# A change to a kernel

A Trainium2 kernel in raw Bass. Each change is traced through the code before it is run; then its result is given, and at the end why.

## The inputs

The reference program's inputs, by name, type and shape:

~~~text
x: float32 [6250, 256]
src: int32 [100000]
dst: int32 [100000]
edge_attr_3: float32 [100000, 3]
edge_type_8: int32 [100000]
L0_gnn_W1: float32 [256, 259]
L0_gnn_b1: float32 [256]
L0_gnn_W2: float32 [256, 512]
L1_gnn_weight: float32 [8, 256, 256]
L1_gnn_bias: float32 [256]
L2_gnn_W: float32 [256, 256]
L2_gnn_att_src: float32 [8, 32]
L2_gnn_att_dst: float32 [8, 32]
L2_gnn_bias: float32 [256]
L2_gnn_gamma: float32 [256]
L2_gnn_beta: float32 [256]
L3_gnn_W: float32 [256, 256]
L3_gnn_b: float32 [256]
~~~

## The kernel

This version passes the check below. Parts that the changes do not touch are left out, as marked.

~~~python
from contextlib import ExitStack
import numpy as np
import concourse.bass as bass
from concourse import mybir
F32 = mybir.dt.float32
BF16 = mybir.dt.bfloat16
I32 = mybir.dt.int32
ALU = mybir.AluOpType
ACT = mybir.ActivationFunctionType
AX = mybir.AxisListType
P = 128
D = 256
HEADS, DH = 8, 32
# ... lines 14 to 17 left out
U = 16
REC = 8
PLACE = 7
AW = D + HEADS
# ... lines 22 to 43 left out
    def count(self, t, back=0):
        c = self.size * t[0] + t[1] + 1 - back
        return None if isinstance(c, int) and c <= 0 else c
# ... lines 47 to 74 left out
def wait_count(eng, sem, count):
    if count is not None and not (isinstance(count, int) and count <= 0):
        eng.wait_ge(sem, count)
class Places:
    def __init__(self, eng, values, ring, back, max_val, least=0):
        self.eng, self.ring, self.back, self.max_val, self.least = eng, ring, back, max_val, least
# ... lines 81 to 116 left out
def constants(nc, c, ctx):
# ... lines 118 to 121 left out
    c.ident = sb("ident", [P, P], F32)
# ... lines 123 to 127 left out
    c.before, c.upto = sb("before", [P, P], F32), sb("upto", [P, P], F32)
# ... lines 129 to 132 left out
    with ExitStack() as st:
        sem = lambda name: nc.alloc_semaphore(name)
# ... lines 135 to 137 left out
        def _(pool):
# ... lines 139 to 143 left out
            nc.gpsimd.memset(c.ident[:, :], 0.0).then_inc(made, 1)
# ... lines 145 to 155 left out
            for m in (c.ident, c.ident_bf):
# ... lines 157 to 180 left out
def list_stage(nc, c, edges, other=None, first=0, end=0):
    sh = c.sh
    NB, ND, COLS, NT = sh.NB, sh.ND, sh.COLS, sh.NT
# ... lines 184 to 188 left out
    with ExitStack() as st:
        sb = lambda name, shape, dt=F32: st.enter_context(nc.sbuf_tensor(f"{name}_{kind}", shape, dt))
        sem = lambda name: nc.alloc_semaphore(f"{name}_{kind}")
# ... lines 192 to 255 left out
        def _(dve):
# ... lines 257 to 288 left out
            else:
                nc.vector.tensor_copy(rec_i[:, :, 2], dst_i[:, :])
                link(nc.vector.tensor_scalar(rec_i[:, :, 0], third[:, :], sh.N, None, ALU.mult))
                link(nc.vector.tensor_tensor(rec_i[:, :, 0], rec_i[:, :, 0], dst_i[:, :], ALU.add))
            dve.wait_ge(counted, NB)
            link(nc.vector.tensor_tensor_scan(incl[0:NB, :], allone[0:NB, :], psT[0:NB, 0:COLS], 0.0, ALU.mult, ALU.add))
            nc.vector.tensor_copy(nb[0:NB, :], incl[0:NB, COLS - 1:COLS]).then_inc(ranked, 1)
            if by_dst:
# ... lines 297 to 301 left out
                nc.vector.scalar_tensor_tensor(over[0:NB, :], nt[0:NB, :], float(-P), nb[0:NB, :],
                                               ALU.mult, ALU.add).then_inc(tiled, 1)
# ... lines 304 to 316 left out
            if by_dst:
# ... lines 318 to 321 left out
                for k, (a, z) in enumerate(halves):
                    nc.vector.tensor_scalar(c.tile_base[:, a:z], ps[1 + k][:, 0:z - a], float(P), None, ALU.mult)
                    nc.vector.tensor_scalar(late[:, ahead + a:ahead + z], ps[1 + k][0:1, 0:z - a], float(XW), None, ALU.mult)
                    nc.vector.tensor_scalar(node[:, ahead_node + a:ahead_node + z], ps[1 + k][32:33, 0:z - a], float(2 * HEADS), None, ALU.mult)
                    link(nc.vector.scalar_tensor_tensor(off_f[:, a:z], tile_no[:, a:z], float(P), ps[3 + k][:, 0:z - a],
                                                        ALU.mult, ALU.add))
# ... lines 328 to 332 left out
        def _(pe):
# ... lines 334 to 344 left out
            if by_dst:
# ... lines 346 to 348 left out
                for k, (a, z) in enumerate(halves):
                    nc.tensor.matmul(ps[1 + k][:, 0:z - a], c.ones[0:NB, :], past[0:NB, a:z], start=True, stop=True).then_inc(summed, 1)
                    nc.tensor.matmul(ps[3 + k][:, 0:z - a], over[0:NB, 0:1].to_broadcast([NB, P]), past[0:NB, a:z],
                                     start=True, stop=True).then_inc(summed, 1)
def place_stage(nc, c, edges):
# ... lines 354 to 356 left out
    with ExitStack() as st:
        sb = lambda name, shape, dt=F32: st.enter_context(nc.sbuf_tensor(f"{name}_{kind}", shape, dt))
        sem = lambda name: nc.alloc_semaphore(f"{name}_{kind}")
# ... lines 360 to 387 left out
        def _(pe):
            for d in range(NB):
                wait_count(pe, raised, d - 3)
                ps = psG[d % 4]
                for a, z in col_halves:
                    nc.tensor.matmul(ps[:, a:z], c.digit_of[0:64 + NB, d:d + 1].to_broadcast([64 + NB, P]),
# ... lines 394 to 434 left out
def edge_pass(nc, c, kind, table, width, index_word, mode):
    sh = c.sh
    NT = sh.NT
    base_f, off_i = c.tile_base, c.tile_off
    rec_d = c.rec_dst
    ring = Ring(NT, U)
    lag = LAG[mode]
    nm = f"{mode}_{index_word}_{kind}"
    cols = {"attend": AW, "max": 0}[mode]
    with ExitStack() as st:
        sb = lambda name, shape, dt: st.enter_context(nc.sbuf_tensor(f"{name}_{nm}", shape, dt))
        pt = lambda name, shape=(P, 512): st.enter_context(nc.psum_tensor(f"{name}_{nm}", list(shape), F32))
        sem = lambda name: nc.alloc_semaphore(f"{name}_{nm}")
        rec = sb("recs", [P, U, REC], F32)
        rec_i = rec[:, :, :].bitcast(I32)
        got = sb("got", [P, U, HEADS if mode == "max" else AW], F32)
        hot = sb("hot", [P, U, P], BF16 if mode == "max" else F32)
        rel = sb("rel", [P, 2, 4], F32)
        rels = sem("rels")
        hot_on_act = mode == "attend"
        gap = sb("gap", [P, 2, 4, P], F32) if hot_on_act else None
        gaps = sem("gaps")
        rec_in = [sem(f"rec_in{s}") for s in range(U)]
        row_in = [sem(f"row_in{s}") for s in range(U)]
        hots, sums, added, start = sem("hots"), sem("sums"), sem("added"), sem("start")
        cleared = sem("cleared")
        if mode == "attend":
            hotT = sb("hotT", [P, 4, P], F32)
            z = sb("z", [P, 2, 2, HEADS], F32)
            msg = sb("msg", [P, 8, AW], F32)
# ... lines 465 to 470 stand in the diff
        if mode == "max":
            out_of = sb("out_of", [P, 4, P], BF16)
            diag = sb("diag", [P, 4, HEADS, P], BF16)
            ident4 = sb("ident4", [P, 4, P], BF16)
            top = sb("top", [P, 4, HEADS], F32)
# ... lines 476 to 483 stand in the diff
            n = fours(t) - back
            return None if isinstance(n, int) and n <= 0 else n
        def pair(t):
            return U // 2 * t[0] + t[1] // 2
        def pairs_done(t, back):
            n = pair(t) + 1 - back
            return None if isinstance(n, int) and n <= 0 else n
        block = st.enter_context(nc.Block())
        @block.sync
        def _(sp):
            if mode == "attend":
                sp.dma_start(beta[:, :], row(c.beta_in, D)).then_inc(beta_in, 16)
            gate = Gate(sp, c.passed["sp"])
            offs = Places(nc.sync, off_i, ring, 0, sh.EP - P)
            def step(i, u):
# ... lines 499 to 511 left out
        def _(pool):
# ... lines 513 to 515 left out
            def step(i, u):
                t = ring.at(i, u)
                free = msgs if mode == "attend" else sums
# ... lines 519 to 528 left out
        def _(dve):
# ... lines 530 to 535 left out
            def add(i, u, back):
# ... lines 537 to 545 left out
                wait_count(dve, added, ring.count(t, 1))
                if mode == "max":
# ... lines 548 to 552 left out
                    nc.vector.tensor_tensor(here, here, top[:, k, :], ALU.max).then_inc(added, 1)
                else:
                    here = c.acc[:, :, :].rearrange("p b w -> p (b w)")[:, bass.ds(place, cols)]
                    nc.vector.tensor_tensor(here, here, psS[t[1] % banks][:, 0:cols], ALU.add).then_inc(added, 1)
# ... lines 557 to 565 left out
                    here, base = base, here
                nc.vector.tensor_tensor(rel[:, u // 4 % 2, :], here, base, ALU.subtract).then_inc(rels, 1)
            def one_hot(i, u):
                t = ring.at(i, u)
                if hot_on_act or t is None or u % 4:
                    return
                dve.wait_ge(rels, fours(t))
                iota = c.iota_bf if mode == "max" else c.iota
                nc.vector.tensor_tensor(hot[:, u:u + 4, :], iota[:, :].unsqueeze(1).to_broadcast([P, 4, P]),
                                        rel[:, u // 4 % 2, :].unsqueeze(2).to_broadcast([P, 4, P]), ALU.is_equal).then_inc(hots, 1)
            if mode == "attend":
                def step(i, u):
                    begin(i, u)
                    scores = ring.at(i, u, 6)
                    if scores is not None and not scores[1] % 2:
                        scores = None
                    if scores is not None:
                        k, q = scores[1] // 2 % 2, 3 * pair(scores)
                        n = psN[k][:, 0:4 * HEADS].rearrange("p (t w) -> p t w", t=2)
                        for s_ in (scores[1] - 1, scores[1]):
                            dve.wait_ge(row_in[s_], 16 * (scores[0] + 1))
                        dve.wait_ge(nodes, ring.count(scores))
                        wait_count(dve, ws, pairs_done(scores, 2))
                        nc.vector.tensor_tensor(z[:, k, :, :], n[:, :, 0:HEADS], got[:, scores[1] - 1:scores[1] + 1, D:AW],
                                                ALU.add).then_inc(zchain, 1)
                    if (t := ring.at(i, u, 10)) is not None:
                        dve.wait_ge(ws, pair(t) + 1)
# ... lines 593 to 599 stand in the diff
                                                       ALU.mult, ALU.max).then_inc(zchain, 1)
                    add(i, u, lag)
                    if scores is not None:
                        dve.wait_ge(zchain, q + 2)
                        nc.vector.scalar_tensor_tensor(z[:, k, :, :], z[:, k, :, :], c.peak[:, 0:1], n[:, :, HEADS:2 * HEADS],
                                                       ALU.subtract, ALU.subtract).then_inc(zchain, 1)
                    one_hot(i, u)
                    if isinstance(i, int) and i == 0 and u < sh.NB // OWN:
                        here = c.acc[:, OWN * u:OWN * (u + 1), 0:D].rearrange("p b (h d) -> p b h d", d=DH)
                        nc.vector.tensor_tensor(here, here, c.own[:, OWN * u:OWN * (u + 1), :].unsqueeze(3).to_broadcast(
                            [P, OWN, HEADS, DH]), ALU.mult).then_inc(cleared, 1)
                    if isinstance(i, int) and (i, u) == (0, sh.NB // OWN):
                        nc.vector.tensor_copy(c.acc[:, 0:sh.NB, D:AW], c.own[:, :, :])
                        nc.vector.memset(c.acc[:, sh.NB, :], 0.0).then_inc(cleared, 1)
                def beside(i, u):
# ... lines 615 to 623 left out
            else:
                def step(i, u):
                    begin(i, u)
                    one_hot(i, u)
                    if (t := ring.at(i, u)) is not None:
# ... lines 629 to 631 left out
                        nc.vector.tensor_scalar(out_of[:, k, :], hot[:, u, :], -1.0, BIG, ALU.add, ALU.mult).then_inc(outs_, 1)
                    if (t := ring.at(i, u, 3)) is not None:
# ... lines 634 to 636 left out
                        for h in range(HEADS // 2):
                            last = nc.vector.tensor_scalar(diag[:, k, h, :], c.ident_bf[:, :], got[:, t[1], h:h + 1], None, ALU.mult)
# ... lines 639 to 645 left out
        def _(act):
            def one_hot(i, u):
                if (t := ring.at(i, u)) is not None and u % 4 == 0:
                    act.wait_ge(rels, fours(t))
                    wait_count(act, hots, fours_before(t, 2))
                    for k in range(4):
                        last = nc.scalar.activation(gap[:, u // 4 % 2, k, :], c.iota[:, :], ACT.Abs, bias=rel[:, u // 4 % 2, k:k + 1])
                    last.then_inc(gaps, 1)
                if (t := ring.at(i, u, 1)) is not None and t[1] % 4 == 0:
                    act.wait_ge(gaps, fours(t))
                    wait_count(act, sums, ring.count((t[0], t[1] + 3), U))
                    nc.scalar.activation(hot[:, t[1]:t[1] + 4, :], gap[:, t[1] // 4 % 2, :, :], ACT.Relu,
                                         bias=c.ones[:, 0:1], scale=-1.0).then_inc(hots, 1)
            if mode == "attend":
                def step(i, u):
                    one_hot(i, u)
                    if (t := ring.at(i, u, 7)) is not None and t[1] % 2:
# ... lines 663 to 668 stand in the diff
                        wait_count(act, nodes, ring.count(t, 4))
                        nc.scalar.copy(hotT[:, t[1] % 4, :], psF[t[1] % 2][:, 0:P]).then_inc(hotTs, 1)
                def beside(i, u):
                    if u == 4:
                        wait_count(act, joined, 2 * i)
                        nc.scalar.activation(h[:, 0, :], c.x[:, bass.ds(i, 1), :].rearrange("p a d -> p (a d)"), ACT.Relu,
                                             bias=c.nbias[:, bass.ds(i, 1)], scale=c.rstd[:, bass.ds(i, 1)]).then_inc(hs, 1)
                ring.run_beside(act, step, beside, sh.NB, 7)
            elif mode == "max":
                def step(i, u):
                    if (t := ring.at(i, u, 3)) is not None:
                        k = t[1] % 4
                        act.wait_ge(row_in[t[1]], 16 * (t[0] + 1))
                        wait_count(act, sums, ring.count(t, 4))
                        for h in range(HEADS // 2, HEADS):
                            last = nc.scalar.activation(diag[:, k, h, :], c.ident_bf[:, :], ACT.Copy, scale=got[:, t[1], h:h + 1])
                        last.then_inc(diag_a, 1)
                ring.run(act, step, lag=3)
        @block.tensor
        def _(pe):
            def gather_sum(i, u, back, rows, ready):
                t = ring.at(i, u, back)
                if t is None:
# ... lines 692 to 698 stand in the diff
                def step(i, u):
                    if u == 0:
                        places.load(i)
                    gather_sum(i, u, 11, lambda t: msg[:, t[1] % 8, :],
                               lambda t: [(msgs, ring.count(t))])
                    if (t := ring.at(i, u, NODE_LAG)) is not None:
                        place = places.of(u)
                        pe.wait_ge(hotTs, ring.count(t))
                        done = pairs_done(t, 2)
                        wait_count(pe, zchain, None if done is None else 3 * done)
                        nc.tensor.matmul(psN[t[1] // 2 % 2][:, 2 * HEADS * (t[1] % 2):2 * HEADS * (t[1] % 2 + 1)],
                                         hotT[:, t[1] % 4, :],
                                         c.node[:, :, :].rearrange("p b w -> p (b w)")[:, bass.ds(place, 2 * HEADS)],
                                         start=True, stop=True).then_inc(nodes, 1)
                    if (t := ring.at(i, u)) is not None:
                        pe.wait_ge(hots, fours(t))
                        wait_count(pe, hotTs, ring.count(t, 2))
                        nc.tensor.transpose(psF[u % 2][:, 0:P], hot[:, u, :], c.ident[:, :]).then_inc(turned, 1)
                ring.run(pe, step, lag=11)
            else:
                def step(i, u):
                    if (t := ring.at(i, u, 4)) is not None:
                        k = t[1] % 4
                        ps = psM[k]
                        pe.wait_ge(outs_, ring.count(t))
                        wait_count(pe, tops, ring.count(t, 4))
                        pe.wait_ge(diag_v, ring.count(t))
                        pe.wait_ge(diag_a, ring.count(t))
                        for half in range(2):
                            o = ps[:, 512 * half:512 * half + 512]
                            nc.tensor.matmul(o, out_of[:, k, :], ident4[:, :, :], start=True, stop=False)
                            last = nc.tensor.matmul(o, hot[:, t[1], :], diag[:, k, 4 * half:4 * half + 4, :], start=False, stop=True)
                        last.then_inc(sums, 1)
                ring.run(pe, step, lag=4)
class PairTables:
    def __init__(self, nc, c, kind, st, shared):
        sb = lambda name, shape, dt=F32: st.enter_context(nc.sbuf_tensor(f"{name}_of_{kind}", shape, dt))
        sem = lambda name: nc.alloc_semaphore(f"{name}_of_{kind}")
# ... lines 737 to 747 left out
    def dve(self, dve):
# ... lines 749 to 751 left out
        base_f, table, done = c.pair_base[self.kind], c.pair_table[self.kind], c.done[self.kind]
# ... lines 753 to 770 left out
        link(nc.vector.scalar_tensor_tensor(self.cut[0:NB, :], nb[0:NB, :], 0.0, self.low[0:NB, :], ALU.is_gt, ALU.mult))
# ... lines 772 to 779 left out
        for k, (a, z) in enumerate(self.halves):
            bucket, cuts, ends = self.ps[k][:, 0:z - a], self.ps[2 + k][:, 0:z - a], self.ps[4 + k][:, 0:z - a]
            nc.vector.tensor_scalar(base_f[:, a:z], bucket, float(P), None, ALU.mult)
            nc.vector.tensor_scalar(table[0:1, ahead + a:ahead + z], bucket[0:1, :], float(XW), None, ALU.mult)
            nc.vector.scalar_tensor_tensor(done[:, a:z], ends[0:1, :], 1.0, self.tile_no[0:1, a:z], ALU.add, ALU.add)
            link(nc.vector.tensor_tensor(self.at[:, a:z], self.tile_no[:, a:z], cuts, ALU.subtract))
        nc.vector.tensor_scalar(self.at_i[64:65, :], self.at[64:65, :], most, None, ALU.min)
        nc.vector.tensor_scalar(table[32:33, EARLY:EARLY + NT], self.at[32:33, :], most, float(P), ALU.min, ALU.mult)
# ... lines 788 to 790 left out
        nc.vector.tensor_scalar(table[64:65, ahead_got:ahead_got + NT], self.at_i[64:65, :], float(AW), None,
                                ALU.mult).then_inc(self.told, 1)
    def tensor(self, pe, free):
# ... lines 794 to 801 left out
        for k, (a, z) in enumerate(self.halves):
            nc.tensor.matmul(self.ps[k][:, 0:z - a], c.ones[0:NB, :], self.past[0:NB, a:z], start=True, stop=True)
            nc.tensor.matmul(self.ps[2 + k][:, 0:z - a], self.cut[0:NB, 0:1].to_broadcast([NB, P]), self.past[0:NB, a:z],
                             start=True, stop=True)
            nc.tensor.matmul(self.ps[4 + k][:, 0:z - a], self.cut[0:NB, 0:1].to_broadcast([NB, P]), self.over[0:NB, a:z],
# ... lines 807 to 830 left out
def pair_pass(nc, c, kind, table, width, index_word, mode):
# ... lines 832 to 834 left out
    base_f, words, done = c.pair_base[kind], c.pair_table[kind], c.done[kind]
# ... lines 836 to 840 left out
    with ExitStack() as st:
        sb = lambda name, shape, dt: st.enter_context(nc.sbuf_tensor(f"{name}_{nm}", shape, dt))
        pt = lambda name, shape=(P, 512): st.enter_context(nc.psum_tensor(f"{name}_{nm}", list(shape), F32))
        sem = lambda name: nc.alloc_semaphore(f"{name}_{nm}")
        tile_rec = sb("tile_rec", [P, U, REC], F32)
        rec = sb("recs", [P, U, REC], F32)
        got = sb("got", [P, U, AW], F32)
        hot = sb("hot", [P, U, P], F32)
# ... lines 849 to 852 left out
        landed, rels, hots, sums, added, start, cleared = [
            sem(x) for x in ("landed", "rels", "hots", "sums", "added", "start", "cleared")]
        if mlp:
# ... lines 856 to 860 left out
            msg = sb("msg", [P, 8, D], F32)
            pre = sb("pre", [P, 4, D], F32)
            w1b = sb("w1b", [3, D], F32)
            turned, feats, edged, pres, msgs, w_in = [sem(x) for x in ("turned", "feats", "edged", "pres", "msgs", "w_in")]
            spreads, w_split, w_laid, padded = sem("spreads"), sem("w_split"), sem("w_laid"), sem("padded")
            psF = st.enter_context(nc.psum_tensor(f"psF_{nm}", [P, 1024], BF16))
            psE = [pt(f"psE{k}") for k in range(4)]
        used = pres if mlp else sums
        banks = 3 if mlp else 4
        psS = [pt(f"psS{k}") for k in range(banks)]
        def bank_back(t):
            if banks == 4:
                return 4
            return {0: 1, 1: 4, 2: 4}.get(t[1], 3)
# ... lines 875 to 881 left out
        def _(sp):
# ... lines 883 to 892 left out
            pairs_of = Places(nc.sync, (done, 0), tiles, U, sh.NT, least=1)
# ... lines 894 to 925 left out
        def _(dve):
# ... lines 927 to 938 left out
            if mlp:
                slots = Places(nc.vector, (words[64:65, :], got_lag), pairs, got_lag, (U - 1) * AW)
                needs = Places(nc.vector, (words[96:97, :], got_lag // share), shared, got_lag // share, sh.COLS, least=1)
            def add(i, u):
# ... lines 943 to 950 left out
                wait_count(dve, added, pairs.count(t, 1))
                here = c.acc[:, :, :].rearrange("p b w -> p (b w)")[:, bass.ds(places.of(u), cols)]
                nc.vector.tensor_tensor(here, here, psS[t[1] % banks][:, 0:cols], ALU.add).then_inc(added, 1)
# ... lines 954 to 961 left out
            def one_hot(i, u):
# ... lines 963 to 966 left out
                for k in range(4):
                    last = nc.vector.tensor_scalar(hot[:, u + k, :], c.iota[:, :], rel[:, u // 4 % 2, k:k + 1], None, ALU.is_equal)
                last.then_inc(hots, 1)
            def step(i, u):
                begin(i, u)
                if mlp:
# ... lines 973 to 975 left out
                    if (t := pairs.at(i, u, got_lag)) is not None:
# ... lines 977 to 979 left out
                        wait_count(dve, msgs, pairs.count(t, 4))
# ... lines 981 to 987 left out
        def _(act):
# ... lines 989 to 1004 left out
            def step(i, u):
# ... lines 1006 to 1008 left out
                if (t := pairs.at(i, u)) is not None and t[1] % 4 == 0:
                    for s_ in range(t[1], t[1] + 4):
                        act.wait_ge(rec_in[s_], 16 * (t[0] + 1))
                    wait_count(act, turned, fours_before(t, 2))
                    parts = rec[:, t[1]:t[1] + 4, :].bitcast(BF16)[:, :, 4:13]
                    nc.scalar.copy(spread[:, t[1] // 4 % 2, :, 0:27].rearrange("p s (j r) -> p s j r", r=9),
                                   parts.unsqueeze(2).to_broadcast([P, 4, 3, 9])).then_inc(spreads, 1)
                if (t := pairs.at(i, u, 1)) is not None and t[1] % 4 == 0:
                    act.wait_ge(turned, fours(t))
                    wait_count(act, edged, fours_before(t, 2))
                    nc.scalar.copy(feat[:, t[1] // 4 % 2, :], psF[:, 0:P]).then_inc(feats, 1)
                if (t := pairs.at(i, u, 5)) is not None:
                    act.wait_ge(pres, pairs.count(t))
                    wait_count(act, sums, pairs.count(t, 8))
                    nc.scalar.activation(msg[:, t[1] % 8, :], pre[:, t[1] % 4, :], ACT.Relu).then_inc(msgs, 1)
            pairs.run(act, step, lag=5 if mlp else 0)
        @block.tensor
        def _(pe):
            if mlp:
                pe.wait_ge(w_laid, 36 * 16)
            else:
                slots = Places(nc.tensor, (words[64:65, :], got_lag), pairs, got_lag, (U - 1) * AW)
                needs = Places(nc.tensor, (words[96:97, :], got_lag // share), shared, got_lag // share, sh.COLS, least=1)
                flat = got[:, :, :].rearrange("p s w -> p (s w)")
            def step(i, u):
                if not mlp:
# ... lines 1035 to 1037 left out
                    if (t := pairs.at(i, u)) is not None:
# ... lines 1039 to 1041 left out
                        wait_count(pe, added, pairs.count(t, bank_back(t)))
                        nc.tensor.matmul(psS[t[1] % banks][:, 0:cols], hot[:, t[1], :], flat[:, bass.ds(slots.of(u), cols)],
                                         start=True, stop=True).then_inc(sums, 1)
                    return
                if (t := pairs.at(i, u)) is not None and u % 4 == 0:
                    pe.wait_ge(spreads, fours(t))
                    wait_count(pe, feats, fours_before(t, 1))
                    nc.tensor.transpose(psF[:, 0:P], spread[:, u // 4 % 2, :, :].rearrange("p s r -> p (s r)"),
                                        c.ident_bf[:, :]).then_inc(turned, 1)
# ... lines 1051 to 1057 left out
                if (t := pairs.at(i, u, 8)) is not None:
                    pe.wait_ge(msgs, pairs.count(t))
                    pe.wait_ge(hots, fours(t))
                    wait_count(pe, added, pairs.count(t, bank_back(t)))
                    nc.tensor.matmul(psS[t[1] % banks][:, 0:cols], hot[:, t[1], :], msg[:, t[1] % 8, :],
# ... lines 1063 to 1079 left out
def norm_ends(nc, c, dve, roots):
# ... lines 1081 to 1085 left out
    nc.vector.scalar_tensor_tensor(c.nbias[:, :], c.stat[:, :, 0], -1.0, c.rstd[:, :], ALU.mult, ALU.mult)
# ... lines 1087 to 1090 left out
def row(ap, n):
    return ap.rearrange("(a n) -> a n", a=1).to_broadcast([P, n])
def stats_stage(nc, c, edges, first, end):
    sh = c.sh
    ring = Ring(sh.NB, 7)
    nm = "stats"
    with ExitStack() as st:
        sb = lambda name, shape, dt=F32: st.enter_context(nc.sbuf_tensor(f"{name}_{nm}", shape, dt))
        stats, moments = sb("stats", [P, 7, 6]), sb("moments", [P, 7, 2])
        stated = nc.alloc_semaphore(f"stated_{nm}")
# ... lines 1101 to 1116 left out
def table_stage(nc, c, layer, edges, first, end):
    sh = c.sh
    G = 7
    ring = Ring(sh.NB, G)
# ... lines 1121 to 1124 left out
    with ExitStack() as st:
        sb = lambda name, shape, dt=F32: st.enter_context(nc.sbuf_tensor(f"{name}_{nm}", shape, dt))
        pt = lambda name: st.enter_context(nc.psum_tensor(f"{name}_{nm}", [P, 512], F32))
        sem = lambda name: nc.alloc_semaphore(f"{name}_{nm}")
# ... lines 1129 to 1134 left out
        psT = [pt("psT0"), pt("psT1")]
        psO = [pt(f"psO{k}") for k in range(4)]
        w_in, hs, turned, hTs, made, outs = [sem(x) for x in ("w_in", "hs", "turned", "hTs", "made", "outs")]
# ... lines 1138 to 1177 left out
        def _(act):
            def step(i, u):
                if (t := ring.at(i, u)) is not None:
                    T = ring.count(t) - 1
                    wait_count(act, turned, ring.count(t, G))
                    nc.scalar.activation(h[:, u, :], c.x[:, bass.ds(T, 1), :].rearrange("p a d -> p (a d)"), ACT.Relu,
                                         bias=c.nbias[:, bass.ds(T, 1)], scale=c.rstd[:, bass.ds(T, 1)]).then_inc(hs, 1)
                if (t := ring.at(i, u, 2)) is not None:
                    act.wait_ge(turned, ring.count(t))
                    wait_count(act, made, ring.count(t, G - 2))
                    nc.scalar.copy(hT[:, t[1], :], psT[t[1] % 2][:, 0:D]).then_inc(hTs, 1)
# ... lines 1189 to 1207 left out
        def _(pe):
            pe.wait_ge(w_in, 16 * {0: 2, 1: NREL}[layer])
            def step(i, u):
                if (t := ring.at(i, u)) is not None:
                    pe.wait_ge(hs, ring.count(t))
                    wait_count(pe, hTs, ring.count(t, 1 if u == 0 else 2))
                    for k in range(2):
                        last = nc.tensor.transpose(psT[u % 2][:, k * P:(k + 1) * P], h[:, u, k * P:(k + 1) * P], c.ident[:, :])
                    last.then_inc(turned, 1)
# ... lines 1217 to 1228 left out
def sage_update(nc, c, edges, first, end):
    sh = c.sh
    G = 7
    ring = Ring(sh.NB, G)
    with ExitStack() as st:
        sb = lambda name, shape, dt=F32: st.enter_context(nc.sbuf_tensor(f"{name}_sage", shape, dt))
        pt = lambda name: st.enter_context(nc.psum_tensor(f"{name}_sage", [P, 512], F32))
        sem = lambda name: nc.alloc_semaphore(f"{name}_sage")
# ... lines 1237 to 1242 left out
        psT = [pt("psT0"), pt("psT1")]
        psO = [pt("psO0"), pt("psO1")]
        w_in, hns, turned, turned_back, made, rs, sqs, step_, stated = [sem(x) for x in (
            "w_in", "hns", "turned", "turned_back", "made", "rs", "sqs", "step_", "stated")]
# ... lines 1247 to 1258 left out
        def _(act):
            def step(i, u):
                if (t := ring.at(i, u)) is not None:
                    T = ring.count(t) - 1
                    wait_count(act, turned, ring.count(t, G))
                    nc.scalar.activation(hn[:, u, 0:D], c.x[:, bass.ds(T, 1), :].rearrange("p a d -> p (a d)"), ACT.Relu,
                                         bias=c.nbias[:, bass.ds(T, 1)], scale=c.rstd[:, bass.ds(T, 1)])
                    nc.scalar.copy(hn[:, u, D:2 * D], c.acc[:, bass.ds(T, 1), 0:D].rearrange("p a d -> p (a d)")).then_inc(hns, 1)
# ... lines 1267 to 1280 left out
        def _(pe):
            pe.wait_ge(w_in, 16)
            def step(i, u):
                if (t := ring.at(i, u)) is not None:
                    pe.wait_ge(hns, ring.count(t))
                    wait_count(pe, turned_back, ring.count(t, 1 if u == 0 else 2))
                    for k in range(4):
                        last = nc.tensor.transpose(psT[u % 2][:, k * P:(k + 1) * P], hn[:, u, k * P:(k + 1) * P], c.ident[:, :])
                    last.then_inc(turned, 1)
# ... lines 1290 to 1298 left out
        def _(dve):
            def round_end(i):
# ... lines 1301 to 1305 left out
                for s in range(G):
                    here = c.x[:, bass.ds(G * i + s, 1), :].rearrange("p a d -> p (a d)")
                    last = nc.vector.scalar_tensor_tensor(here, r[:, s, :], nrm[:, s:s + 1], here, ALU.mult, ALU.add)
# ... lines 1309 to 1313 left out
            def a_round(i):
                for s in range(G):
                    t = (i, s)
                    dve.wait_ge(turned, ring.count(t))
# ... lines 1318 to 1321 left out
def rgcn_update(nc, c):
    sh = c.sh
    G = 7
    ring = Ring(sh.NB, G)
    R = ring.rounds
    with ExitStack() as st:
        sb = lambda name, shape, dt=F32: st.enter_context(nc.sbuf_tensor(f"{name}_rgcn", shape, dt))
        pt = lambda name: st.enter_context(nc.psum_tensor(f"{name}_rgcn", [P, 512], F32))
        sem = lambda name: nc.alloc_semaphore(f"{name}_rgcn")
# ... lines 1331 to 1337 left out
        psT = [pt("psT0"), pt("psT1")]
        psO = [pt(f"psO{k}") for k in range(4)]
        b_in, degs, deg_root, sums, xs, stated = [sem(x) for x in ("b_in", "degs", "deg_root", "sums", "xs", "stated")]
        w_in, w_made, begun, rooted, scaled, normed = [sem(x) for x in ("w_in", "w_made", "begun", "rooted", "scaled", "normed")]
        hs, turned, hTs, made, outs, noted = [sem(x) for x in ("hs", "turned", "hTs", "made", "outs", "noted")]
# ... lines 1343 to 1345 left out
        def _(sp):
# ... lines 1347 to 1350 left out
            def send(i, u):
# ... lines 1352 to 1355 left out
                sp.dma_start(c.gtab[bass.ds(P * T, rows), :], flat(c.acc[0:rows, bass.ds(T, 1), 0:AW])).then_inc(left, 16)
                sp.dma_start(c.stab[bass.ds(P * T, rows), :], flat(c.acc[0:rows, bass.ds(T, 1), D:AW])).then_inc(left, 16)
# ... lines 1358 to 1362 left out
        def _(act):
# ... lines 1364 to 1368 left out
            def rows(i):
                act.wait_ge(normed, i + 1)
                for s in range(G + 4):
                    if s < G:
                        T = G * i + s
                        if s == 0:
                            wait_count(act, turned, G * i)
                        nc.scalar.activation(h[:, s, :], flat(c.x[:, bass.ds(T, 1), :]), ACT.Relu,
                                             bias=c.nbias[:, bass.ds(T, 1)], scale=c.rstd[:, bass.ds(T, 1)]).then_inc(hs, 1)
                    if 2 <= s < G + 2:
                        act.wait_ge(turned, G * i + s - 1)
                        if s == 2:
                            wait_count(act, made, G * i)
                        nc.scalar.copy(hT[:, s - 2, :], psT[s % 2][:, 0:D]).then_inc(hTs, 1)
                    if s >= 4:
                        act.wait_ge(made, G * i + s - 3)
                        nc.scalar.copy(flat(c.acc[:, bass.ds(G * i + s - 4, 1), :]), psO[s % 4][:, 0:XW]).then_inc(outs, 1)
# ... lines 1386 to 1391 left out
        def _(dve):
# ... lines 1393 to 1396 left out
            def update(i):
                here = c.acc[:, G * i:G * (i + 1), 0:D]
                nc.vector.tensor_tensor(here, here, bias[:, :].unsqueeze(1).to_broadcast([P, G, D]), ALU.add).then_inc(sums, 1)
# ... lines 1400 to 1413 left out
            def norms(i):
# ... lines 1415 to 1417 left out
                nc.vector.scalar_tensor_tensor(c.nbias[:, G * i:G * (i + 1)], moments[:, i % 2, :, 0], -1.0,
                                               c.rstd[:, G * i:G * (i + 1)], ALU.mult, ALU.mult).then_inc(normed, 1)
# ... lines 1420 to 1423 left out
            for a in range(2):
                for k in range(2):
                    nc.vector.tensor_tensor(prod[:, k, :], w[:, k, 0:D], att[:, a, :], ALU.mult).then_inc(w_made, 1)
                    n += 1
                    dve.wait_ge(w_made, n)
                    nc.vector.tensor_reduce(w[:, k, D + HEADS * a:D + HEADS * (a + 1)],
                                            prod[:, k, :].rearrange("p (h d) -> p h d", d=DH), AX.X, ALU.add).then_inc(w_made, 1)
# ... lines 1431 to 1440 left out
            nc.vector.tensor_tensor(c.dinv[:, :], deg[:, :], pos[:, :], ALU.mult)
# ... lines 1442 to 1444 left out
        def _(pe):
            pe.wait_ge(w_made, 8)
            def a_round(i):
                for s in range(G + 1):
                    if s < G:
                        pe.wait_ge(hs, G * i + s + 1)
                        wait_count(pe, hTs, G * i + s - 1 if s else G * i)
                        for k in range(2):
                            last = nc.tensor.transpose(psT[s % 2][:, k * P:(k + 1) * P], h[:, s, k * P:(k + 1) * P], c.ident[:, :])
                        last.then_inc(turned, 1)
# ... lines 1455 to 1463 left out
def range_stage(nc, c):
    sh = c.sh
    with ExitStack() as st:
        sb = lambda name, shape, dt=F32: st.enter_context(nc.sbuf_tensor(f"{name}_range", shape, dt))
        sem = lambda name: nc.alloc_semaphore(f"{name}_range")
# ... lines 1469 to 1479 left out
        def _(dve):
# ... lines 1481 to 1483 left out
            nc.vector.tensor_scalar(most[:, HEADS:2 * HEADS], most[:, HEADS:2 * HEADS], -1.0, None, ALU.mult).then_inc(tops, 1)
# ... lines 1485 to 1487 left out
            nc.vector.tensor_copy(c.top[:, :, 0:HEADS], every[:, 0:HEADS].unsqueeze(1).to_broadcast([P, sh.NB + 1, HEADS]))
# ... lines 1489 to 1492 left out
def attention_guard(nc, c):
    sh = c.sh
    with ExitStack() as st:
# ... lines 1496 to 1498 left out
        chain, zs, mosts, alls = [nc.alloc_semaphore(f"{x}_guard") for x in ("chain", "zs", "mosts", "alls")]
# ... lines 1500 to 1507 left out
        def _(dve):
# ... lines 1509 to 1516 left out
            link(nc.vector.scalar_tensor_tensor(m[:, :, :], m[:, :, :], SLOPE, m[:, :, :], ALU.mult, ALU.max))
            nc.vector.tensor_reduce(most[:, :], m[:, :, :].rearrange("p b h -> p (b h)"), AX.X, ALU.max).then_inc(mosts, 1)
            link(nc.vector.tensor_tensor(z[:, :, :], a_src, a_dst, ALU.add))
            link(nc.vector.scalar_tensor_tensor(z[:, :, :], z[:, :, :], SLOPE, z[:, :, :], ALU.mult, ALU.max))
            nc.vector.tensor_tensor(z[:, :, :], z[:, :, :], m[:, :, :], ALU.subtract).then_inc(zs, 1)
            link(nc.vector.scalar_tensor_tensor(low[:, :], c.peak[:, :], SLOPE, c.peak[:, :], ALU.mult, ALU.max))
# ... lines 1523 to 1528 left out
        def _(act):
            act.wait_ge(zs, 1)
            nc.scalar.activation(c.own[:, :, :], z[:, :, :], ACT.Exp)
def attention_update(nc, c):
# ... lines 1533 to 1537 left out
    with ExitStack() as st:
        sb = lambda name, shape, dt=F32: st.enter_context(nc.sbuf_tensor(f"{name}_gat", shape, dt))
        pt = lambda name: st.enter_context(nc.psum_tensor(f"{name}_gat", [P, 512], F32))
        sem = lambda name: nc.alloc_semaphore(f"{name}_gat")
# ... lines 1542 to 1548 left out
        psM, psV = pt("psM"), pt("psV")
        par_in, rden_s, rowed, folded, added = [sem(x) for x in ("par_in", "rden_s", "rowed", "folded", "added")]
# ... lines 1551 to 1556 left out
        by_head = lambda ap: ap.rearrange("p b (h d) -> p b h d", d=DH)
        over_rows = lambda ap: ap.unsqueeze(1).to_broadcast([P, G, D])
# ... lines 1559 to 1570 left out
        def _(dve):
            nc.vector.reciprocal(rden[:, :, :], c.acc[:, 0:sh.NB, D:AW]).then_inc(rden_s, 1)
# ... lines 1573 to 1576 left out
            for g in range(R + 1):
                if g < R:
                    nc.vector.tensor_tensor(by_head(group(g)), by_head(group(g)),
                                            rden[:, G * g:G * (g + 1), :].unsqueeze(3).to_broadcast([P, G, HEADS, DH]),
                                            ALU.mult).then_inc(rowed, 1)
# ... lines 1582 to 1585 left out
            nc.vector.scalar_tensor_tensor(mean[:, :], psM[:, 0:D], 1.0 / N, bias[:, :], ALU.mult, ALU.add).then_inc(meant, 1)
# ... lines 1587 to 1595 left out
            nc.vector.tensor_scalar(scale[:, :], psV[:, 0:D], 1.0 / N, EPS, ALU.mult, ALU.add).then_inc(var_in, 1)
# ... lines 1597 to 1599 left out
            nc.vector.tensor_tensor(scale[:, :], scale[:, :], gamma[:, :], ALU.mult).then_inc(scale_s, 1)
            dve.wait_ge(scale_s, 2)
            dve.wait_ge(centred, R)
            def update(g):
                nc.vector.tensor_tensor(prod[:, g % 2, :, :], group(g), over_rows(scale[:, :]), ALU.mult).then_inc(prods, 1)
# ... lines 1605 to 1619 left out
            def norms(g):
# ... lines 1621 to 1624 left out
                nc.vector.tensor_tensor(here, here, c.dinv[:, G * g:G * (g + 1)], ALU.mult).then_inc(shifted, 1)
                dve.wait_ge(shifted, 3 * g + 2)
                nc.vector.scalar_tensor_tensor(shift[:, g % 2, :], moments[:, g % 2, :, 0], -1.0, here, ALU.mult, ALU.mult).then_inc(shifted, 1)
# ... lines 1628 to 1635 left out
        def _(act):
            for g in range(R):
                act.wait_ge(centred, g + 1)
                wait_count(act, folded, R + g - 1)
                wait_count(act, added, R * (G - HERE + 1) + (g - 1) * (G - HERE + 1) if g >= 2 else 0)
# ... lines 1641 to 1653 left out
        def _(pe):
            def over_nodes(ps, source, ready, phase, done):
                for g in range(R):
                    pe.wait_ge(ready, g + 1)
                    for s in range(HERE, G):
                        rows = sh.LAST if G * g + s == sh.NB - 1 else P
                        nc.tensor.matmul(ps[:, 0:D], c.ones[0:rows, :], source(g)[0:rows, s, :], start=(g == 0 and s == HERE),
                                         stop=False, skip_group_check=True).then_inc(added, 1)
                    pe.wait_ge(folded, R * phase + g + 1)
                    last = nc.tensor.matmul(ps[:, 0:D], c.ones[:, :], some[:, g, :], start=False, stop=(g == R - 1), skip_group_check=True)
                    if g < R - 1:
                        last.then_inc(added, 1)
                last.then_inc(done, 1)
            over_nodes(psM, group, rowed, 0, summed)
            over_nodes(psV, lambda g: sq[:, g % 2, :, :], squared, 1, varied)
def gcn_output(nc, c):
    sh = c.sh
    G = 7
    ring = Ring(sh.NB, G)
    with ExitStack() as st:
        sb = lambda name, shape, dt=F32: st.enter_context(nc.sbuf_tensor(f"{name}_gcn", shape, dt))
        pt = lambda name: st.enter_context(nc.psum_tensor(f"{name}_gcn", [P, 512], F32))
        sem = lambda name: nc.alloc_semaphore(f"{name}_gcn")
# ... lines 1677 to 1679 left out
        psT = [pt("psT0"), pt("psT1")]
        psO = [pt("psO0"), pt("psO1")]
        w_in, scaled, turned, aTs, made, ys, zs, outs = [sem(x) for x in (
            "w_in", "scaled", "turned", "aTs", "made", "ys", "zs", "outs")]
# ... lines 1684 to 1701 left out
        def _(act):
            def step(i, u):
                if (t := ring.at(i, u)) is not None:
                    T = ring.count(t) - 1
                    wait_count(act, turned, ring.count(t, G))
                    nc.scalar.activation(a[:, u, :], flat(c.acc[:, bass.ds(T, 1), 0:D]), ACT.Copy,
                                         scale=c.dinv[:, bass.ds(T, 1)]).then_inc(scaled, 1)
                if (t := ring.at(i, u, 2)) is not None:
                    act.wait_ge(turned, ring.count(t))
                    wait_count(act, made, ring.count(t, G - 2))
                    nc.scalar.copy(aT[:, t[1], :], psT[t[1] % 2][:, 0:D]).then_inc(aTs, 1)
            ring.run(act, step, lag=2)
        @block.tensor
        def _(pe):
            pe.wait_ge(w_in, 32)
            def step(i, u):
                if (t := ring.at(i, u)) is not None:
                    pe.wait_ge(scaled, ring.count(t))
                    wait_count(pe, aTs, ring.count(t, 1 if u == 0 else 2))
                    for k in range(2):
                        last = nc.tensor.transpose(psT[u % 2][:, k * P:(k + 1) * P], a[:, u, k * P:(k + 1) * P], c.ident[:, :])
                    last.then_inc(turned, 1)
# ... lines 1724 to 1732 left out
        def _(dve):
            dve.wait_ge(w_in, 32)
            def step(i, u):
# ... lines 1736 to 1739 left out
                if (t := ring.at(i, u, 2)) is not None:
# ... lines 1741 to 1743 left out
                    nc.vector.scalar_tensor_tensor(z[:, t[1], :], y[:, t[1], :], SLOPE, y[:, t[1], :], ALU.mult, ALU.max).then_inc(zs, 1)
# ... lines 1745 to 1755 left out
def gnn_stack(nc, x_in, src_in, dst_in, attr_in, type_in, w1t_in, b1_in, w2t_in, wrel_in, bias1_in, watt_in,
# ... lines 1757 to 1767 left out
    c.gtab, c.stab, c.htab = dram("gtab", [sh.N, AW]), dram("stab", [sh.N, HEADS]), dram("htab", [sh.N, D])
    with ExitStack() as ctx:
# ... lines 1770 to 1773 left out
        tile_table, done = sb("tile_table", [P, sh.NT + U], I32), sb("done", [P, sh.NT], I32)
        c.done = {"dst": done[0:1, :], "src": done[32:33, :]}
# ... lines 1776 to 1814 left out
        stage(nc, edge_pass, c, "dst", c.gtab, AW, 0, "attend")
# ... lines 1816 to 1836 left out
~~~

## The check

Each version is built for the chip and then run in the instruction-level simulator with its race detector on. The run must end, and the outputs must be finite and agree with the reference within bounds. A version can fail by a data race, a semaphore race, a deadlock, NaN or inf, wrong values, a read of memory that it has not written, or a refusal by the build. The simulator fills memory that was never written with NaN and refuses most reads of bytes that still belong to an earlier tile.

## Change 1, to the kernel above

~~~diff
--- before.py
+++ after.py
@@ -463,8 +463,8 @@
             z = sb("z", [P, 2, 2, HEADS], F32)
             msg = sb("msg", [P, 8, AW], F32)
             turned, hotTs, nodes, ws, msgs, zchain = [sem(x) for x in ("turned", "hotTs", "nodes", "ws", "msgs", "zchain")]
-            psF = [pt("psF0"), pt("psF1")]
-            psN = [pt("psN0"), pt("psN1")]
+            psF = pt("psF")
+            psN = [pt(f"psN{k}") for k in range(4)]
             h = sb("h", [P, 1, D], F32)
             beta = sb("beta", [P, D], F32)
             hs, joined, beta_in = sem("hs"), sem("joined"), sem("beta_in")
@@ -476,8 +476,12 @@
             diag_a, diag_v, outs_, tops = [sem(x) for x in ("diag_a", "diag_v", "outs", "tops")]
             psM = [pt(f"psM{k}", (P, 1024)) for k in range(4)]
         else:
-            banks = 4
+            banks = 3
             psS = [pt(f"psS{k}") for k in range(banks)]
+        def bank_back(t):
+            return {0: 1, 1: 4, 2: 4}.get(t[1], 3)
+        def weights(t):
+            return psN[t[1] // 2 % 4][:, 4 * HEADS:6 * HEADS].rearrange("p (t w) -> p t w", t=2)
         def fours(t):
             return U // 4 * t[0] + t[1] // 4 + 1
         def fours_before(t, back):
@@ -581,7 +585,7 @@
                         scores = None
                     if scores is not None:
                         k, q = scores[1] // 2 % 2, 3 * pair(scores)
-                        n = psN[k][:, 0:4 * HEADS].rearrange("p (t w) -> p t w", t=2)
+                        n = psN[scores[1] // 2 % 4][:, 0:4 * HEADS].rearrange("p (t w) -> p t w", t=2)
                         for s_ in (scores[1] - 1, scores[1]):
                             dve.wait_ge(row_in[s_], 16 * (scores[0] + 1))
                         dve.wait_ge(nodes, ring.count(scores))
@@ -593,7 +597,7 @@
                         nc.vector.tensor_tensor(
                             msg[:, t[1] % 8, 0:D].rearrange("p (h d) -> p h d", d=DH),
                             got[:, t[1], 0:D].rearrange("p (h d) -> p h d", d=DH),
-                            msg[:, t[1] % 8, D:AW].unsqueeze(2).to_broadcast([P, HEADS, DH]), ALU.mult).then_inc(msgs, 1)
+                            weights(t)[:, t[1] % 2, :].unsqueeze(2).to_broadcast([P, HEADS, DH]), ALU.mult).then_inc(msgs, 1)
                     if scores is not None:
                         dve.wait_ge(zchain, q + 1)
                         nc.vector.scalar_tensor_tensor(z[:, k, :, :], z[:, k, :, :], SLOPE, z[:, k, :, :],
@@ -663,11 +667,12 @@
                         act.wait_ge(zchain, 3 * pair(t) + 3)
                         wait_count(act, sums, ring.count(t, 8))
                         m = t[1] % 8
+                        nc.scalar.activation(weights(t), z[:, t[1] // 2 % 2, :, :], ACT.Exp)
                         nc.scalar.activation(msg[:, m - 1:m + 1, D:AW], z[:, t[1] // 2 % 2, :, :], ACT.Exp).then_inc(ws, 1)
                     if (t := ring.at(i, u, 2)) is not None:
                         act.wait_ge(turned, ring.count(t))
                         wait_count(act, nodes, ring.count(t, 4))
-                        nc.scalar.copy(hotT[:, t[1] % 4, :], psF[t[1] % 2][:, 0:P]).then_inc(hotTs, 1)
+                        nc.scalar.copy(hotT[:, t[1] % 4, :], psF[:, 0:P]).then_inc(hotTs, 1)
                 def beside(i, u):
                     if u == 4:
                         wait_count(act, joined, 2 * i)
@@ -692,7 +697,7 @@
                     return
                 for s_, n_ in ready(t):
                     pe.wait_ge(s_, n_)
-                wait_count(pe, added, ring.count(t, banks))
+                wait_count(pe, added, ring.count(t, bank_back(t)))
                 nc.tensor.matmul(psS[t[1] % banks][:, 0:cols], hot[:, t[1], :], rows(t), start=True, stop=True).then_inc(sums, 1)
             if mode == "attend":
                 places = Places(nc.tensor, c.node_i, ring, NODE_LAG, sh.NB * 2 * HEADS)
@@ -704,16 +709,16 @@
                     if (t := ring.at(i, u, NODE_LAG)) is not None:
                         place = places.of(u)
                         pe.wait_ge(hotTs, ring.count(t))
-                        done = pairs_done(t, 2)
-                        wait_count(pe, zchain, None if done is None else 3 * done)
-                        nc.tensor.matmul(psN[t[1] // 2 % 2][:, 2 * HEADS * (t[1] % 2):2 * HEADS * (t[1] % 2 + 1)],
+                        done = pairs_done(t, 4)
+                        wait_count(pe, msgs, None if done is None else 2 * done)
+                        nc.tensor.matmul(psN[t[1] // 2 % 4][:, 2 * HEADS * (t[1] % 2):2 * HEADS * (t[1] % 2 + 1)],
                                          hotT[:, t[1] % 4, :],
                                          c.node[:, :, :].rearrange("p b w -> p (b w)")[:, bass.ds(place, 2 * HEADS)],
                                          start=True, stop=True).then_inc(nodes, 1)
                     if (t := ring.at(i, u)) is not None:
                         pe.wait_ge(hots, fours(t))
-                        wait_count(pe, hotTs, ring.count(t, 2))
-                        nc.tensor.transpose(psF[u % 2][:, 0:P], hot[:, u, :], c.ident[:, :]).then_inc(turned, 1)
+                        wait_count(pe, hotTs, ring.count(t, 1))
+                        nc.tensor.transpose(psF[:, 0:P], hot[:, u, :], c.ident[:, :]).then_inc(turned, 1)
                 ring.run(pe, step, lag=11)
             else:
                 def step(i, u):
~~~

### Trace

1. Hunks in order.
   - PSUM: `psF` goes from two tensors to one; `psN` from two to four.
   - `banks` goes 4 to 3 for `psS`. New helpers are `bank_back(t)` and `weights(t)`, the latter being columns 32:48 of `psN[pair % 4]`.
   - DVE scores read `psN[scores[1] // 2 % 4]`.
   - The DVE message multiply takes its weights from `weights(t)` in PSUM instead of `msg[..., D:AW]`.
   - ACT gains a second `Exp`, written to `weights(t)`; the hotT copy reads the single `psF`.
   - `gather_sum` waits `added` with `bank_back(t)`.
   - The PE node matmul goes to `psN[.. % 4]` and waits `msgs` 2·(pairs back 4) instead of `zchain`. The transpose writes `psF` and waits `hotTs` back 1.

2. PSUM space. `pt` defaults to (P, 512) fp32, 2 KiB per partition, one bank. Before: 2 + 2 + 4 = 8. After: 1 + 4 + 3 = 8. The Trainium skill's PSUM page gives 8 banks, so it fits exactly. In "max" mode `psM` is 4 × 1024 fp32 = 8 banks, unchanged; `weights` is a closure never called there, and `gather_sum` is not used.

3. Shapes and legality. `psN[..][:, 32:48]` rearranged with t=2 is [P, 2, 8]; `z[:, k, :, :]` is [P, 2, 8]. ACT writes fp32 into PSUM, which is allowed. DVE reads `got` (SBUF) and `weights(t)[:, t[1] % 2, :]` broadcast to [P, 8, 32] (PSUM). That is one PSUM tensor input, within the page's limit of one. The scores op also has one PSUM input, as `z` or `got` is in SBUF.

4. Do the weights land before they are read, under the right index? For tiles 0 and 1, ACT at t=(0,1) writes `psN[0]`, both halves. DVE for tile 0 reads `psN[0]` half 0, for tile 1 half 1, after `dve.wait_ge(ws, pair(t) + 1)` = 1. `ws` is raised by the second `Exp`, behind the first on ACT's strict FIFO. A queue order alone is not a completion claim, but `sage_update` has this shape too: an activation without an increment, then a copy with `hns`, and PE reads both halves. Elements pass one pipe in order, so the later instruction's completion covers the earlier one. Tile 15 gives 15//2%4 = 3; tile 16 (u=0) gives bank 0, pair 8, and 8 % 4 = 0. The ring of 8 pairs divides by 4, so there is no seam.

5. Does the node matmul overwrite a bank in use? For pair 4 (tile 8), `pairs_done(t, 4)` = 4 + 1 − 4 = 1, so it waits `msgs >= 2`: tiles 0 and 1 have been multiplied. Those multiplies follow `ws >= 1`, which follows ACT's `zchain >= 3*0+3`, which follows both DVE reads of `n` for pair 0. Every access of the old pair is thus finished. Pairs 0 to 3 give None. For pair 8, 2·5 = 10, so tiles 8 and 9 (pair 4, bank 0) are done.

6. Can two engines meet in one psN bank inside a pair? PE writes tile 2p and 2p+1. DVE starts after `nodes` = 2p+2. ACT's `weights` write follows `zchain` 3p+3, the last DVE read of `n`. DVE returns after `ws`. PE returns after `msgs`. The phases are sequential, and neighbouring pairs p±1, p±2, p±3 lie in other banks. The page's collision rule by bank × quadrant is met.

7. Written bits: each node matmul is `start=True`, clearing the bank's bits but not data. The next `start=True` in the bank after ACT's write is pair p+4, already ordered behind the last read. Nothing accumulates onto ACT's columns, so the cleared bits do not matter.

8. The single `psF`. Transpose of tile t waits `hotTs >= t`, meaning the copy of tile t−1 is complete; the copy of t waits `turned >= t+1`. Tile 0 has no wait, tile 1 waits 1, tile 16 waits 16. PE and ACT never share the bank at once.

9. The `psS` ring of 3. u=0 uses bank 0, last used by u=15 (15 % 3 = 0): back 1. u=1 uses bank 1, last used by u=13: back 4. u=2 uses bank 2, last used by u=14: back 4. u=3 to 15: back 3. `bank_back` gives exactly these. DVE `add` reads `psS[t[1] % banks]`, the same index. In the first round, u=0, 1 and 2 yield counts ≤ 0 and no wait.

10. Deadlock through `msgs`? Node tile 2p at PE step 2p+NODE_LAG needs message 2p−7, made in DVE step 2p+3. Ahead of it there are scores of tile 2p−3, whose nodes belong to pair p−2, and `ws` from ACT step 2p. The old `zchain` wait for pair p−2 also pointed at DVE step 2p+3, later within the step. The new wait reaches no further forward.

11. Deadlock through `psF`? Transpose t needs the copy of t−1 in ACT step t+1, which waits `nodes >= t−4`, tile t−5. PE issues that node at step t−5+NODE_LAG, before the transpose of step t when NODE_LAG ≤ 5. The old form allowed 6. ACT step t+1 also takes `Exp` of tile t−6, whose scores are DVE step t, needing nodes of t−6. The `hots` wait at t%4 = 0 already made PE depend on ACT step t+1. NODE_LAG is not printed; the scores stage at lag 6 and the copy at lag 2 place it between them, so 3 to 5 is natural.

12. Deadlock through back 1? Gather of G=16i at PE step G+11 needs `add` of G−1 in DVE step G−1+lag. With lag 11 that is step G+10, needing nodes to tile G+4, issued by PE step G+4+NODE_LAG. With lag 12 or 13 DVE passes scores of tile G+5, needing node step G+5+NODE_LAG ≤ G+10, again NODE_LAG ≤ 5. ACT's `sums` back 8 wait for tile G+3 needs sum G−5, already issued. LAG["attend"] is not printed, so this closes only for ordinary values.

13. Other readers: `msg[.., D:AW]` is still written by the second `Exp`, so the denominators reach `psS`. `z` reuse waits `ws`, after both reads. Multiplying a register expression by 2 instead of 3 changes nothing in kind.

14. Weighing. Banks, counts and values all close. The riskiest new access is ACT's write of `weights(t)` in a bank shared with PE and DVE, closed by `wait_count(pe, msgs, ... 2 * done)` together with `zchain` 3·pair+3. What remains is a hang if NODE_LAG or the add lag is unusually large, on unprinted lines. The forecast is a pass.

Verdict before the run: it passes the check (chance of passing: 82 in 100).

### Result

The version passed the check. It also gave the right result on a Trainium2 chip.

## Why change 1 passed

A near version failed with a data race:

~~~text
PsumBankConflict: PSUM bank conflict (core 0): DVE READ(psW_attend_0_dst) and the earlier Activation WRITE(psW_attend_0_dst) both use PSUM bank 4, partitions 0-31, and nothing orders them: the earlier instruction is Activation instruction #3508 and engine DVE is only synchronized with Activation instructions through #3504.
Prior Instruction I-21675 : ACT Activation wait:S[zchain_attend_0_dst]>=6 out=[dt.float32@psW_attend_0_dst_set+16:[[512, 128], [1, 16]]] in=[dt.float32@z_attend_0_dst_set+16:[[32, 128], [1, 16]], 0, 1, 0] func=ActivationFunctionType.Exp 
[cut]
~~~

From that version to this one (the hunks that bear on the fault; 2 others are left out):

~~~diff
--- before.py
+++ after.py
@@ -464,8 +464,6 @@
             msg = sb("msg", [P, 8, AW], F32)
             turned, hotTs, nodes, ws, msgs, zchain = [sem(x) for x in ("turned", "hotTs", "nodes", "ws", "msgs", "zchain")]
-            psF = [pt("psF0"), pt("psF1")]
-            psN = [pt("psN0"), pt("psN1")]
-            psW = pt("psW")
-            weight = psW[:, 0:8 * HEADS].rearrange("p (t w) -> p t w", t=8)
+            psF = pt("psF")
+            psN = [pt(f"psN{k}") for k in range(4)]
             h = sb("h", [P, 1, D], F32)
             beta = sb("beta", [P, D], F32)
@@ -483,4 +481,6 @@
         def bank_back(t):
             return {0: 1, 1: 4, 2: 4}.get(t[1], 3)
+        def weights(t):
+            return psN[t[1] // 2 % 4][:, 4 * HEADS:6 * HEADS].rearrange("p (t w) -> p t w", t=2)
         def fours(t):
             return U // 4 * t[0] + t[1] // 4 + 1
@@ -598,5 +598,5 @@
                             msg[:, t[1] % 8, 0:D].rearrange("p (h d) -> p h d", d=DH),
                             got[:, t[1], 0:D].rearrange("p (h d) -> p h d", d=DH),
-                            weight[:, t[1] % 8, :].unsqueeze(2).to_broadcast([P, HEADS, DH]), ALU.mult).then_inc(msgs, 1)
+                            weights(t)[:, t[1] % 2, :].unsqueeze(2).to_broadcast([P, HEADS, DH]), ALU.mult).then_inc(msgs, 1)
                     if scores is not None:
                         dve.wait_ge(zchain, q + 1)
@@ -668,10 +668,10 @@
                         wait_count(act, sums, ring.count(t, 8))
                         m = t[1] % 8
-                        nc.scalar.activation(weight[:, m - 1:m + 1, :], z[:, t[1] // 2 % 2, :, :], ACT.Exp)
+                        nc.scalar.activation(weights(t), z[:, t[1] // 2 % 2, :, :], ACT.Exp)
                         nc.scalar.activation(msg[:, m - 1:m + 1, D:AW], z[:, t[1] // 2 % 2, :, :], ACT.Exp).then_inc(ws, 1)
                     if (t := ring.at(i, u, 2)) is not None:
                         act.wait_ge(turned, ring.count(t))
                         wait_count(act, nodes, ring.count(t, 4))
-                        nc.scalar.copy(hotT[:, t[1] % 4, :], psF[t[1] % 2][:, 0:P]).then_inc(hotTs, 1)
+                        nc.scalar.copy(hotT[:, t[1] % 4, :], psF[:, 0:P]).then_inc(hotTs, 1)
                 def beside(i, u):
                     if u == 4:
@@ -710,7 +710,7 @@
                         place = places.of(u)
                         pe.wait_ge(hotTs, ring.count(t))
-                        done = pairs_done(t, 2)
-                        wait_count(pe, zchain, None if done is None else 3 * done)
-                        nc.tensor.matmul(psN[t[1] // 2 % 2][:, 2 * HEADS * (t[1] % 2):2 * HEADS * (t[1] % 2 + 1)],
+                        done = pairs_done(t, 4)
+                        wait_count(pe, msgs, None if done is None else 2 * done)
+                        nc.tensor.matmul(psN[t[1] // 2 % 4][:, 2 * HEADS * (t[1] % 2):2 * HEADS * (t[1] % 2 + 1)],
                                          hotT[:, t[1] % 4, :],
                                          c.node[:, :, :].rearrange("p b w -> p (b w)")[:, bass.ds(place, 2 * HEADS)],
~~~

The easiest place to break was the weights' PSUM home. ACT writes them for one pair while DVE multiplies by those of another.

In the near version all eight tile slots sat in one tensor, `psW`. ACT's write at `+16`, 16 elements long, is slots 2 and 3, pair 1 (`zchain>=6` = 3·1+3). DVE read `psW` with ACT synchronised only through #3504, while the write was #3508. DVE was likely still multiplying pair 0. The addresses may differ, but the message counts bank 4, partitions 0-31, as the conflict. The Trainium skill's PSUM page gives the same bank × quadrant rule for the chip, even for disjoint columns.

Here `return psN[t[1] // 2 % 4][:, 4 * HEADS:6 * HEADS]` puts pair 0 in `psN[0]` and pair 1 in `psN[1]`, so that ACT write and DVE read use different banks. Inside one bank the users take turns: PE raises `nodes`, DVE reads, `zchain` reaches 3·pair+3, ACT writes and raises `ws`, and DVE multiplies and raises `msgs`. PE returns four pairs later behind `wait_count(pe, msgs, None if done is None else 2 * done)`; for pair 4 that is `msgs >= 2`, both multiplies of pair 0.

The single `psF` and the `psS` ring of three, down from four in the kernel above, pay for the two extra `psN` banks: 1 + 4 + 3 = 8. `wait_count(pe, hotTs, ring.count(t, 1))` keeps its two users apart.

The trace in hindsight. The forecast was right. Steps 4 to 6 decided it: one bank per pair, four pairs round, and the `msgs` wait.

Step 12 is false where it says that with lag 11 the DVE step G+10 needs nodes to tile G+4. DVE takes scores only at odd tiles (`if scores is not None and not scores[1] % 2:` sets `scores = None`), and G+4 is even, so by that step DVE has needed nodes only to tile G+3. The slip is on the cautious side and leaves the verdict alone. The same step's `sums` number holds: `ring.count(t, 8)` at tile G+3 gives G+4−8 = G−4, the count reached by the sum of tile G−5 when tiles start at 0.

Steps 10 to 12 rested on `NODE_LAG` and `LAG[mode]`, which are not printed, and guessed ordinary values; the result settles that no deadlock occurs. Step 4 rested on a completion order argued from one pipe and a similar stage; the race detector accepted it and the chip run was right.

To carry over. When one engine's results move into PSUM for another to read, check by bank × quadrant, not by column, that writes for one slot cannot meet reads of another. Then check that the bank's next writer waits for its last reader.
